# A change to a kernel

A Trainium2 kernel in raw Bass. Each change is traced through the code before it is run; then its result is given, and at the end why.

## The inputs

From the reference program:

~~~python
kernel_name = 'mk_conv_seq_d2_conv_nchw256_1a2510'
~~~

The reference program's inputs, by name, type and shape:

~~~text
x: float32 [8, 256, 56, 56]
L0_conv_theta_w: float32 [128, 256]
L0_conv_theta_b: float32 [128]
L0_conv_phi_w: float32 [128, 256]
L0_conv_phi_b: float32 [128]
L0_conv_g_w: float32 [128, 256]
L0_conv_g_b: float32 [128]
L0_conv_out_w: float32 [256, 128]
L0_conv_out_b: float32 [256]
L0_conv_bn_gamma: float32 [256]
L0_conv_bn_beta: float32 [256]
L0_conv_bn_mean: float32 [256]
L0_conv_bn_var: float32 [256]
L1_conv_ln_g: float32 [256]
L1_conv_ln_b: float32 [256]
L1_conv_skip_scale: float32 [1]
L1_conv_proj_W: float32 [256, 256]
L1_conv_proj_b: float32 [256]
L1_conv_in_W: float32 [64, 128]
L1_conv_conv_W: float32 [128, 1, 3, 3]
L1_conv_conv_b: float32 [128]
L1_conv_x_proj_W: float32 [4, 36, 128]
L1_conv_dt_W: float32 [4, 128, 4]
L1_conv_dt_b: float32 [4, 128]
L1_conv_A_logs: float32 [512, 16]
L1_conv_Ds: float32 [512]
L1_conv_onorm_g: float32 [128]
L1_conv_onorm_b: float32 [128]
L1_conv_out_W: float32 [128, 64]
~~~

## The kernel

This version passes the check below. Parts that the changes do not touch are left out, as marked.

~~~python
from contextlib import ExitStack
import concourse.bass as bass
from concourse import mybir
F32 = mybir.dt.float32
BF16 = mybir.dt.bfloat16
ALU = mybir.AluOpType
ACT = mybir.ActivationFunctionType
AX = mybir.AxisListType.X
P = 128
B, C, H, W = 8, 256, 56, 56
L = H * W
CH = 8 * W
NC = L // CH
HP, WP = H + 2, W + 2
LP = HP * WP
DI = 128
DM = 64
BR = C // DM
K, N, R = 4, 16, 4
NT = C // P
MT = 112
NM = L // MT
UNITS = B * BR
PAIRS = N // 2
ROUNDS = K * NC
EPS = 1e-5
SMALL = 2.0 ** -8
COLS = ["theta_b", "phi_b", "g_b", "conv_b", "onorm_g", "onorm_b", "skip", "eps", "small"]
COL = {n: i for i, n in enumerate(COLS)}
NCOLS = len(COLS)
for _name, _width in (("out_b", NT), ("gamma", NT), ("beta", NT), ("mean", NT), ("var", NT), ("ln_g", NT),
                      ("ln_b", NT), ("proj_b", NT), ("dt_b", K), ("Ds", K), ("A_logs", K * N)):
    COL[_name] = NCOLS
    NCOLS += _width
TABLES = "natural_log_exp_and_others"
ORDER = [0, 2, 1, 3]
def done(rate, t, i=0):
    return t * rate + (rate + i + 1)
def build(nc, d):
    with ExitStack() as top:
        def sem(name):
            return top.enter_context(nc.semaphore(name))
        def sb(name, shape, dt=F32, scope=top):
            return scope.enter_context(nc.sbuf_tensor(name, shape, dt))
        cols = sb("cols", [P, NCOLS])
        ident = sb("ident", [P, P])
        ones = sb("ones", [P, P])
        ones_di = sb("ones_di", [P, P])
        ones_c = sb("ones_c", [P, P])
        ones3 = sb("ones3", [3, MT], BF16)
        neg_conv_b = sb("neg_conv_b", [P, 1])
        A = sb("A", [P, K * N])
        Ds_sum = sb("Ds_sum", [P, 1])
        dt_shift = sb("dt_shift", [P, K])
        ln_small = sb("ln_small", [P, 2])
        bn_scale = sb("bn_scale", [P, NT])
        bn_shift = sb("bn_shift", [P, NT])
        def col(name, i=0):
            return cols[:, COL[name] + i:COL[name] + i + 1]
        loaded = sem("loaded")
# ... lines 61 to 65 left out
        def passing(eng, name):
            eng.sem_inc(passed[name], 1)
        def rated(name, rate):
            credit[name] = (sem(name), rate)
            return credit[name][0]
# ... lines 71 to 78 left out
        with ExitStack() as s:
# ... lines 80 to 85 left out
            pw = s.enter_context(nc.psum_tensor("pw", [P, K, P], F32))
# ... lines 87 to 127 left out
            h_s = rated("h_s", N)
            c_mm = rated("c_mm", PAIRS)
            p_s = rated("p_s", PAIRS)
            y_mm = rated("y_mm", PAIRS)
            yev = rated("yev", 1)
            bc_mm = rated("bc_mm", 1)
            bc_hi = rated("bc_hi", 1)
            bc_r = rated("bc_r", 1)
            bc_mid = rated("bc_mid", 1)
            bc_lo = rated("bc_lo", 1)
            dt_mm = rated("dt_mm", 1)
            dt_abs = rated("dt_abs", 1)
            dt_relu = rated("dt_relu", 1)
            dt_e = rated("dt_e", 1)
            dt_c = rated("dt_c", 2)
            dt_s = rated("dt_s", 2)
            dt_p = rated("dt_p", 1)
            dt_d = rated("dt_d", 2)
# ... lines 146 to 180 left out
            def _(sp):
                for dst, src in ((cols[:], d["cols"]), (ident[:], d["ident"]), (sel[:], d["sel"]),
                                 (xp[:], d["xp"]), (xdt[:], d["xdt"]), (dtw[:], d["dtw"]),
                                 (inw[:], d["inw2"]), (taps[:], d["taps"]), (w_out[:], d["out_W"]),
                                 (w_proj[:], d["proj_W"].rearrange("(t p) o -> p t o", p=P)),
                                 (w_thph[:], d["thph"].rearrange("(t p) a o -> p t a o", p=P)),
                                 (w_o[:], d["w_o"])):
                    sp.dma_start(dst, src).then_inc(loaded, 16)
            @block.gpsimd
            def _(pool):
                pool.memset(ones[:], 1.0)
                pool.memset(ones_di[:], 1.0 / DI)
                pool.memset(ones_c[:], 1.0 / C)
                pool.memset(ones3[:], 1.0)
                for s_, rate in credit.values():
                    pool.sem_inc(s_, rate)
            @block.tensor
            def _(pe):
                pe.wait_ge(loaded, 16 * 12)
                for k in range(K):
                    mm = pe.matmul(pw[:, k, :], xdt[:, k, :], dtw[:, k, :], start=True, stop=True)
                mm.then_inc(made_pe, 1)
            @block.scalar
            def _(act):
                act.preload_act_table_set(TABLES)
                act.wait_ge(loaded, 16 * 12)
                act.activation(A[:], cols[:, COL["A_logs"]:COL["A_logs"] + K * N], ACT.Exp)\
                   .then_inc(made_act, 1)
                act.activation(tmp[:, 0:NT], cols[:, COL["var"]:COL["var"] + NT], ACT.Ln, bias=col("eps"))\
                   .then_inc(made_act, 1)
                act.activation(ln_small[:, 0:1], col("small"), ACT.Ln, bias=1.0).then_inc(made_act, 1)
                act.wait_ge(made_act, 3)
                act.activation(tmp[:, 2:2 + NT], tmp[:, 0:NT], ACT.Exp, scale=-0.5).then_inc(made_act, 1)
            @block.vector
            def _(dve):
                step = [0]
                def chained(ins):
                    step[0] += 1
                    ins.then_inc(made, 1)
                    dve.wait_ge(made, step[0])
# ... lines 221 to 224 left out
                for j in range(6):
                    dve.tensor_tensor(w_conv[:, j, :], inw[:], taps[:, j, :], ALU.mult)
                dve.tensor_scalar(neg_conv_b[:], col("conv_b"), -1.0, None, ALU.mult)
                chained(dve.tensor_reduce(Ds_sum[:], cols[:, COL["Ds"]:COL["Ds"] + K], AX, ALU.add))
                dve.wait_ge(made_act, 4)
                chained(dve.tensor_scalar(ln_small[:, 1:2], ln_small[:, 0:1], -1.0, None, ALU.mult))
                chained(dve.tensor_scalar(dt_shift[:], cols[:, COL["dt_b"]:COL["dt_b"] + K], ln_small[:, 0:1],
                                          None, ALU.subtract))
                chained(dve.tensor_scalar(A[:], A[:], -1.0, None, ALU.mult))
                g0, b0, m0, o0 = (COL[n] for n in ("gamma", "beta", "mean", "out_b"))
                chained(dve.tensor_tensor(bn_scale[:], cols[:, g0:g0 + NT], tmp[:, 2:2 + NT], ALU.mult))
                chained(dve.tensor_tensor(bn_shift[:], cols[:, o0:o0 + NT], cols[:, m0:m0 + NT], ALU.subtract))
                chained(dve.tensor_tensor(bn_shift[:], bn_shift[:], bn_scale[:], ALU.mult))
                chained(dve.tensor_tensor(bn_shift[:], bn_shift[:], cols[:, b0:b0 + NT], ALU.add))
                dve.wait_ge(made_pe, 1)
                chained(dve.tensor_copy(w_dt[:], pw[:]))
        with ExitStack() as s:
# ... lines 242 to 262 left out
            pp = s.enter_context(nc.psum_tensor("pp", [P, 8, 512], F32))
# ... lines 264 to 285 left out
            def _(pe):
                def scores_t(b, c, m):
                    pe.wait_ge(ex, done(NM, b * NC + c, m - 4))
                    pe.matmul(pp[0:MT, m % 4, 0:CH], ph[:, m * MT:(m + 1) * MT], th[:, bass.ds(c * CH, CH)],
                              start=True, stop=False)
                    pe.matmul(pp[0:MT, m % 4, 0:CH], ones3[:], nrow[:, bass.ds(c * CH, CH)],
                              start=False, stop=True).then_inc(st_mm, 1)
                def weigh(g, m):
                    pe.wait_ge(ex, done(NM, g, m))
                    if m == 0:
                        pe.wait_ge(t0_s, done(1, g - 1))
                    pe.matmul(T, gT[:, m, :], pex[:, m % 4, :], start=(m == 0), stop=(m == NM - 1))\
                      .then_inc(av, 1)
                def chain(g, step):
# ... lines 300 to 311 left out
                    if step == 10:
                        pe.wait_ge(sq_s, done(1, g))
                        pe.matmul(M1, ones_c[:], sq[:, 0, :], start=True, stop=False)
                        pe.matmul(M1, ones_c[:], sq[:, 1, :], start=False, stop=True).then_inc(var_mm, 1)
                def chunk(b, c, chained):
                    g = b * NC + c
                    for m in range(NM + 2):
                        if m < NM:
                            scores_t(b, c, m)
                        if chained:
                            chain(g - 1, m)
                        if m >= 2:
                            weigh(g, m - 2)
# ... lines 325 to 402 left out
                def chunk(b, c, chained):
                    g = b * NC + c
                    for m in range(NM):
                        act.wait_ge(st_mm, done(NM, g, m))
                        act.wait_ge(av, done(NM, g, m - 4))
                        act.wait_ge(acc_s, done(NM, g, m - 4))
                        act.activation(pex[:, m % 4, :], pp[0:MT, m % 4, 0:CH], ACT.Exp, scale=scale)\
                           .then_inc(ex, 1)
                        if chained:
                            chain(g - 1, c - 1, m)
# ... lines 413 to 430 left out
            def _(pool):
                with pool.Fori(0, B * NC) as g:
                    pool.wait_ge(rs_s, done(1, g))
                    pool.wait_ge(xn_s, done(1, g - 1))
                    for t in range(NT):
                        ins = pool.tensor_tensor(xh[:, t, :], xc[:, t, :], rs[:], ALU.mult)
                    ins.then_inc(xh_s, 1)
            @block.vector
            def _(dve):
# ... lines 440 to 457 left out
                def chunk(b, c, chained):
                    g = b * NC + c
                    for m in range(NM):
                        dve.wait_ge(ex, done(NM, g, m))
                        if m == 0:
                            dve.wait_ge(den_mm, done(1, g - 1))
                            dve.tensor_copy(acc[:], pex[:, 0, :]).then_inc(acc_s, 1)
                        else:
                            dve.wait_ge(acc_s, done(NM, g, m - 1))
                            dve.tensor_tensor(acc[:], acc[:], pex[:, m % 4, :], ALU.add).then_inc(acc_s, 1)
                        if chained:
                            chain(g - 1, m)
                with dve.Fori(0, B) as b:
                    with dve.Fori(0, NC) as c:
                        dve.wait_ge(ph_mm, done(1, b * NC + c))
                        dve.tensor_scalar(ph[:, bass.ds(c * CH, CH)], pp[:, 1, 0:CH], col("phi_b"), None,
                                          ALU.add).then_inc(ph_ev, 1)
                    with dve.Fori(0, NC) as c:
                        for j in range(7):
                            dve.wait_ge(s_mm, done(7, b * NC + c, j))
                            bank = 4 * (j % 2)
                            dve.tensor_reduce(mx[:, bass.ds(c, 1), 4 * j:4 * j + 4].rearrange("p a n -> p (a n)"),
                                              pp[0:MT, bank:bank + 4, 0:CH], AX, ALU.max).then_inc(s_max, 1)
                    dve.wait_ge(s_max, done(7, b * NC + (NC - 1), 6))
                    dve.tensor_reduce(mxr[:], mx[:].rearrange("p c n -> p n c"), AX, ALU.max).then_inc(mx_red, 1)
                    dve.wait_ge(mx_t, done(1, b))
                    dve.wait_ge(a_nm, 48 * b)
                    mt = pp[0:NM, 5, 0:MT]
                    dve.tensor_scalar(nh[:, 0, :], mt, -1.0, None, ALU.mult).then_inc(nm_sp, 1)
                    dve.wait_ge(nm_sp, done(5, b, 0))
                    dve.scalar_tensor_tensor(nr[:, 0, :], mt, -1.0, nh[:, 0, :], ALU.mult, ALU.subtract)\
# ... lines 489 to 491 left out
                    dve.wait_ge(nm_sp, done(5, b, 2))
                    dve.tensor_tensor(nr[:, 1, :], nr[:, 0, :], nh[:, 1, :], ALU.subtract).then_inc(nm_sp, 1)
                    dve.wait_ge(nm_sp, done(5, b, 3))
                    dve.tensor_copy(nh[:, 2, :], nr[:, 1, :]).then_inc(nm_sp, 1)
# ... lines 496 to 500 left out
        with ExitStack() as s:
# ... lines 502 to 507 left out
            bc3 = sb("bc3", [P, 2, CH], BF16, scope=s)
            bcr = sb("bcr", [P, CH], scope=s)
# ... lines 510 to 512 left out
            dr = sb("dr", [P, CH], scope=s)
# ... lines 514 to 525 left out
            e_ps = s.enter_context(nc.psum_tensor("e_ps", [P, 2, 512], F32))
            b_ps = s.enter_context(nc.psum_tensor("b_ps", [P, 2, 512], F32))
            c_ps = s.enter_context(nc.psum_tensor("c_ps", [P, 2, 512], F32))
            y_ps = s.enter_context(nc.psum_tensor("y_ps", [P, 512], F32))
            m_ps = s.enter_context(nc.psum_tensor("m_ps", [P, 512], F32))
            Y, M = y_ps[:, 0:CH], m_ps[:, 0:CH]
            block = s.enter_context(nc.Block())
            def natural(q, c):
                return c if q in (0, 1) else NC - 1 - c
            def source(q, c):
                return (xN if q in (0, 2) else xT)[:, bass.ds(natural(q, c) * CH, CH)]
            def sections(eng, body):
                with eng.Fori(0, UNITS) as u:
                    for i, q in enumerate(ORDER):
                        with eng.Fori(0, NC // 2) as c2:
                            for a in (0, 1):
                                c = c2 * 2 + a
                                body(u, u * ROUNDS + c + i * NC, (i * NC + a) % 2, q, c, q, c + 1, i)
                        body(u, u * ROUNDS + (i + 1) * NC - 1, (i * NC + NC - 1) % 2, q, NC - 1,
                             ORDER[(i + 1) % K], 0, i)
            @block.sync
            def _(sp):
                def load_conv(u):
                    src = d["xn"][bass.ds(u * DM, DM)]
                    sp.dma_start(xc_pad[0:DM, :], src).then_inc(c_load, 16)
                    sp.dma_start(xc_pad[DM:P, 0:LP - 1], src[:, 1:LP]).then_inc(c_load, 16)
                def store_tail(u):
                    for c in range(NC):
                        sp.wait_ge(l_bo, done(1, u * NC + c))
                        sp.dma_start(d["bo"][bass.ds(u * DM, DM), c * CH:(c + 1) * CH], bo[:, c % 2, :])\
                          .then_inc(b_store, 16)
# ... lines 557 to 570 left out
            def _(pe):
                def b_pair(t, s, par):
                    pe.wait_ge(b_cp, done(8, t, s - 1))
                    n = 2 * (s % 8)
                    pe.matmul(b_ps[:, 0, 0:CH], sel[:, n, :], bc3[:, par, :], start=True, stop=True)
                    pe.matmul(b_ps[:, 1, 0:CH], sel[:, n + 1, :], bc3[:, par, :], start=True, stop=True)\
                      .then_inc(b_mm, 1)
                def c_pair(t, s, par):
                    pe.wait_ge(p_s, done(8, t, s - 1))
                    n = N + 2 * (s % 8)
                    pe.matmul(c_ps[:, 0, 0:CH], sel[:, n, :], bc3[:, par, :], start=True, stop=True)
                    pe.matmul(c_ps[:, 1, 0:CH], sel[:, n + 1, :], bc3[:, par, :], start=True, stop=True)\
                      .then_inc(c_mm, 1)
                def y_sum(t, s):
                    pe.wait_ge(p_s, done(8, t, s))
                    if s == 0:
                        pe.wait_ge(yev, done(1, t - 1))
                    for i in (0, 1):
                        mm = pe.matmul(Y, ident[:], prod[:, s % 2, i, :], start=(s == 0 and i == 0),
                                       stop=(s == PAIRS - 1 and i == 1))
                    mm.then_inc(y_mm, 1)
                def prep_bc(t, q, c):
                    pe.wait_ge(dt_relu, done(1, t - 1))
                    pe.wait_ge(dt_abs, done(1, t - 1))
                    pe.matmul(M, w_bc[:, q, :], source(q, c), start=True, stop=True).then_inc(bc_mm, 1)
                def prep_dt(t, q, c):
                    pe.wait_ge(bc_hi, done(1, t))
                    pe.wait_ge(bc_r, done(1, t))
                    pe.matmul(M, w_dt[:, q, :], source(q, c), start=True, stop=True).then_inc(dt_mm, 1)
                def m_free(t):
                    if t is not None:
                        pe.wait_ge(dt_relu, done(1, t))
                        pe.wait_ge(dt_abs, done(1, t))
                def conv(v, c, part, t=None):
                    rows = xc_pad[:].rearrange("p (h w) -> p h w", w=WP)
                    for j in part:
                        if j == 0:
                            m_free(t)
                            pe.wait_ge(cv_e, done(1, v - 1))
                        dy, dx = j % 3, 0 if j < 3 else 2
                        mm = pe.matmul(M, w_conv[:, j, :], rows[:, bass.ds(c * 8 + dy, 8), dx:dx + W],
                                       start=(j == 0), stop=(j == 5))
                        if j == 5:
                            mm.then_inc(cv_mm, 1)
                def tail_mean(v, c, t=None):
                    m_free(t)
                    pe.wait_ge(l_yc, done(1, v - 1))
                    pe.matmul(M, ones_di[:], ya[:, bass.ds(c * CH, CH)], start=True, stop=True)\
                      .then_inc(l_mean, 1)
                def tail_var(v, t=None):
                    m_free(t)
                    pe.wait_ge(l_ln, done(1, v - 1))
                    pe.wait_ge(l_sq, done(1, v))
                    pe.matmul(M, ones_di[:], ysq[:], start=True, stop=True).then_inc(l_var, 1)
                def tail_out(v, t=None):
                    m_free(t)
                    pe.wait_ge(l_bo, done(1, v - 1))
                    pe.wait_ge(l_yg, done(1, v))
                    pe.matmul(m_ps[0:DM, 0:CH], w_out[:], yg[:], start=True, stop=True).then_inc(l_out, 1)
                def body(u, t, par, q, c, nq, n_c, sec):
                    last = isinstance(c, int)
                    v, v1 = u * NC, (u + 1) * NC
                    for s in range(1, 9):
                        if s == 7:
                            pe.wait_ge(bc_lo, done(1, t + 1))
                        b_pair(t, s + 1, par if s < 7 else 1 - par)
                        y_sum(t, s - 1)
                        c_pair(t, s, par if s < 8 else 1 - par)
                        if s == 1:
                            if sec == 0:
                                pe.wait_ge(l_yc, done(1, v + c - 1))
                                pe.wait_ge(l_bo, done(1, v - 1))
                                pe.wait_ge(x_s, done(1, v + (NC - 1)))
                            if sec == 1:
                                pe.wait_ge(l_ln, done(1, v + c - 1))
                                pe.wait_ge(l_yc, done(1, v + (NC - 1)))
                                if last:
                                    pe.wait_ge(xt_s, done(1, v + (NC - 2)))
                            if sec == 2:
                                pe.wait_ge(cv_e, done(1, v1 + c - 1))
                                pe.wait_ge(l_ln, done(1, v + (NC - 1)))
                                pe.wait_ge(xt_s, done(1, v + (NC - 1)))
                            if sec == 3:
                                pe.wait_ge(l_bo, done(1, v + c - 1))
                                pe.wait_ge(cv_e, done(1, v1 + (NC - 1)))
                                if last:
                                    pe.wait_ge(x_s, done(1, v1 + (NC - 2)))
                            prep_bc(t + 1, nq, n_c)
                        if s == 2:
                            prep_dt(t + 1, nq, n_c)
                        if s == 5 and sec == 0:
                            tail_mean(v + c, c, t + 1)
                        if s == 5 and sec == 1:
                            tail_var(v + c, t + 1)
                        if s == 5 and sec == 3:
                            tail_out(v + c, t + 1)
                        if s in (5, 6, 7) and sec == 2:
                            conv(v1 + c, c, (2 * (s - 5), 2 * (s - 5) + 1), t + 1)
# ... lines 669 to 673 left out
                pe.wait_ge(x_s, done(1, NC - 1))
                prep_bc(0, ORDER[0], 0)
                prep_dt(0, ORDER[0], 0)
                pe.wait_ge(bc_lo, done(1, 0))
                b_pair(-1, 8, 0)
                b_pair(-1, 9, 0)
                c_pair(-1, 8, 0)
                with pe.Fori(0, UNITS) as u:
                    for i, q in enumerate(ORDER):
                        if i == 2:
                            pe.wait_ge(c_load, 32 * u + 64)
                            passing(pe, "pe")
                        with pe.Fori(0, NC // 2) as c2:
# ... lines 687 to 701 left out
            def _(act):
                act.preload_act_table_set(TABLES)
                def b_copy(t, s):
                    act.wait_ge(b_mm, done(8, t, s))
                    act.wait_ge(dbu_s, done(8, t, s - 4))
                    act.copy(bs[:, s % 4, :, :], b_ps[:, :, 0:CH]).then_inc(b_cp, 1)
                def decay(t, s, q, par):
                    for i in (0, 1):
                        n = 2 * (s % 8) + i
                        act.wait_ge(h_s, done(16, t, 2 * s + i - 2))
                        act.activation(e_ps[:, n % 2, 0:CH], dl[:, par, :], ACT.Exp,
                                       scale=A[:, q * N + n:q * N + n + 1]).then_inc(e_s, 1)
                def prep(t, q, par, s):
                    if s == 1:
                        act.wait_ge(bc_mm, done(1, t))
                        act.wait_ge(c_mm, done(8, t - 2, 7))
                        act.copy(bc3[:, par, :], M).then_inc(bc_hi, 1)
                    if s == 2:
                        act.wait_ge(bc_r, done(1, t))
                        act.copy(bc3[64:P, par, :], bcr[64:P, :]).then_inc(bc_mid, 1)
                    if s == 3:
                        act.wait_ge(dt_mm, done(1, t))
                        act.activation(da[:], M, ACT.Abs, bias=col("dt_b", q)).then_inc(dt_abs, 1)
                        act.wait_ge(dt_abs, done(1, t))
                        act.activation(da[:], da[:], ACT.Exp, scale=-1.0).then_inc(dt_e, 1)
                    if s == 5:
                        act.wait_ge(dt_c, done(2, t, 1))
                        act.activation(da[:], dw[:], ACT.Exp, scale=-0.5).then_inc(dt_s, 1)
                        act.activation(dn[:], dq[:], ACT.Ln, bias=1.0).then_inc(dt_s, 1)
                def conv(v, c):
                    at = bass.ds(c * CH, CH)
                    act.wait_ge(cv_mm, done(1, v))
                    passing(act, "act")
                    act.activation(xN[:, at], M, ACT.Identity, bias=col("conv_b")).then_inc(cv_u, 1)
                    act.activation(sg[:, at], M, ACT.Exp, bias=neg_conv_b[:], scale=-1.0).then_inc(cv_e, 1)
                    act.wait_ge(cv_e, done(1, v))
                    passing(act, "act")
                    act.activation(sg[:, at], sg[:, at], ACT.Ln, bias=1.0).then_inc(cv_l, 1)
                    act.wait_ge(cv_l, done(1, v))
                    passing(act, "act")
                    act.activation(sg[:, at], sg[:, at], ACT.Exp, scale=-1.0).then_inc(cv_s, 1)
                def tail_sq(v, c):
                    act.wait_ge(l_yc, done(1, v))
                    act.wait_ge(l_var, done(1, v - 1))
                    passing(act, "act")
                    act.activation(ysq[:], yc[:, bass.ds(c * CH, CH)], ACT.Square).then_inc(l_sq, 1)
                def tail_rs(v):
                    act.wait_ge(l_var, done(1, v))
                    act.wait_ge(l_yn, done(1, v - 1))
                    act.activation(yrs[:], M, ACT.Ln, bias=col("eps")).then_inc(l_ln, 1)
                    act.wait_ge(l_ln, done(1, v))
                    act.activation(yrs[:], yrs[:], ACT.Exp, scale=-0.5).then_inc(l_rs, 1)
                def tail_affine(v, c):
                    act.wait_ge(l_yn, done(1, v))
                    act.wait_ge(l_out, done(1, v - 1))
                    passing(act, "act")
                    act.activation(yg[:], yc[:, bass.ds(c * CH, CH)], ACT.Identity, bias=col("onorm_b"),
                                   scale=col("onorm_g")).then_inc(l_yg, 1)
                def transpose_x(c):
                    passing(act, "act")
                    act.copy(xT[:, bass.ds(c * CH, CH)].rearrange("p (w h) -> p w h", h=H),
                             xN[:].rearrange("p (h w) -> p w h", w=W)[:, bass.ds(c * 8, 8), :]).then_inc(xt_s, 1)
                def body(u, t, par, q, c, nq, n_c, sec):
                    for s in range(1, 9):
                        if s == 8:
                            act.wait_ge(dt_d, done(2, t + 1, 1))
                        decay(t, s, q if s < 8 else nq, par if s < 8 else 1 - par)
                        b_copy(t, s + 1)
                        if sec == 1 and s == 1:
                            transpose_x(c)
                        prep(t + 1, nq, 1 - par, s)
                        if sec == 1 and s == 2:
                            tail_sq(u * NC + c, c)
                        if sec == 1 and s == 7:
                            tail_rs(u * NC + c)
                        if sec == 2 and s == 8:
                            conv((u + 1) * NC + c, c)
                        if sec == 3 and s == 2:
                            tail_affine(u * NC + c, c)
                with act.Fori(0, NC) as c:
                    conv(c, c)
                for s in (1, 2, 3, 5):
                    prep(0, ORDER[0], 0, s)
                act.wait_ge(dt_d, done(2, 0, 1))
                b_copy(-1, 8)
                decay(-1, 8, ORDER[0], 0)
                b_copy(-1, 9)
                sections(act, body)
                with act.Fori(0, NC) as c:
                    tail_sq(c + UNITS * NC, c)
                    tail_rs(c + UNITS * NC)
                with act.Fori(0, NC) as c:
                    tail_affine(c + UNITS * NC, c)
            @block.gpsimd
            def _(pool):
                def delta_b_u(t, s, par):
                    pool.wait_ge(b_cp, done(8, t, s))
                    pool.wait_ge(h_s, done(16, t, 2 * (s - 4) + 1))
                    pool.tensor_tensor(dbu[:, s % 4, :, :], bs[:, s % 4, :, :],
                                       du[:, par:par + 1, :].to_broadcast([P, 2, CH]), ALU.mult).then_inc(dbu_s, 1)
                def prep(t, q, c, par, s):
                    if s == 6:
                        pool.wait_ge(dt_s, done(2, t, 1))
                        pool.tensor_tensor(dw[:], dw[:], da[:], ALU.mult).then_inc(dt_p, 1)
                        pool.tensor_tensor(dn[:], dn[:], dr[:], ALU.add).then_inc(dt_d, 1)
                        pool.wait_ge(dt_d, done(2, t, 0))
                        pool.wait_ge(e_s, done(16, t - 2, 15))
                        pool.tensor_tensor(dl[:, par, :], dn[:], dw[:], ALU.add).then_inc(dt_d, 1)
                        pool.wait_ge(dt_d, done(2, t, 1))
                        passing(pool, "pool")
                        pool.tensor_tensor(du[:, par, :], dl[:, par, :], source(q, c), ALU.mult).then_inc(dt_u, 1)
                def silu(v, c):
                    at = bass.ds(c * CH, CH)
                    pool.wait_ge(cv_s, done(1, v))
                    passing(pool, "pool")
                    pool.tensor_tensor(xN[:, at], xN[:, at], sg[:, at], ALU.mult).then_inc(x_s, 1)
                def tail_norm(v, c):
                    at = bass.ds(c * CH, CH)
                    pool.wait_ge(l_rs, done(1, v))
                    passing(pool, "pool")
                    pool.tensor_tensor(yc[:, at], yc[:, at], yrs[:], ALU.mult).then_inc(l_yn, 1)
                def body(u, t, par, q, c, nq, n_c, sec):
                    for s in range(1, 9):
                        if s == 7:
                            pool.wait_ge(dt_u, done(1, t + 1))
                        delta_b_u(t, s + 1, par if s < 7 else 1 - par)
                        if sec == 1 and s == 6:
                            pool.wait_ge(xt_s, done(1, u * NC + c))
                        if sec == 3 and s == 6:
                            pool.wait_ge(x_s, done(1, (u + 1) * NC + c))
                        prep(t + 1, nq, n_c, 1 - par, s)
                        if sec == 1 and s == 8:
                            tail_norm(u * NC + c, c)
                        if sec == 3 and s == 2:
                            silu((u + 1) * NC + c, c)
                with pool.Fori(0, NC) as c:
                    silu(c, c)
                pool.wait_ge(x_s, done(1, NC - 1))
                prep(0, ORDER[0], 0, 0, 6)
                pool.wait_ge(dt_u, done(1, 0))
                delta_b_u(-1, 8, 0)
                delta_b_u(-1, 9, 0)
                sections(pool, body)
                with pool.Fori(0, NC) as c:
                    tail_norm(c + UNITS * NC, c)
            @block.vector
            def _(dve):
                def scan(t, s, i, q, first):
                    n = 2 * (s % 8) + i
                    dve.wait_ge(e_s, done(16, t, 2 * s + i))
                    if i == 0:
                        dve.wait_ge(dbu_s, done(8, t, s))
                    a, b, o = e_ps[:, n % 2, 0:CH], dbu[:, s % 4, i, :], h[:, n, :]
                    last = CH - 1
                    if q >= 2:
                        a, b, o, last = a[:, ::-1], b[:, ::-1], o[:, ::-1], 0
                    dve.tensor_tensor_scan(o, a, b, 0.0 if first else h[:, n, last:last + 1],
                                           ALU.mult, ALU.add).then_inc(h_s, 1)
                def product(t, s):
                    dve.wait_ge(c_mm, done(8, t, s))
                    dve.wait_ge(h_s, done(16, t, 2 * s + 1))
                    dve.wait_ge(y_mm, done(8, t, s - 2))
                    n = 2 * (s % 8)
                    dve.tensor_tensor(prod[:, s % 2, :, :], h[:, n:n + 2, :], c_ps[:, :, 0:CH], ALU.mult)\
                       .then_inc(p_s, 1)
                def prep(t, q, par, s):
                    if s == 1:
                        dve.wait_ge(bc_hi, done(1, t))
                        dve.tensor_tensor(bcr[64:P, :], m_ps[64:P, 0:CH], bc3[64:P, par, :], ALU.subtract)\
                           .then_inc(bc_r, 1)
                    if s == 3:
                        dve.wait_ge(bc_mid, done(1, t))
                        dve.tensor_tensor(bc3[96:P, par, :], bcr[96:P, :], bc3[96:P, par, :], ALU.subtract)\
                           .then_inc(bc_lo, 1)
                        dve.wait_ge(dt_abs, done(1, t))
                        dve.tensor_scalar(dr[:], M, dt_shift[:, q:q + 1], ln_small[:, 1:2], ALU.add, ALU.max)\
                           .then_inc(dt_relu, 1)
                    if s == 4:
                        dve.wait_ge(dt_e, done(1, t))
                        dve.tensor_scalar(dq[:], da[:], SMALL, None, ALU.max).then_inc(dt_c, 1)
                        dve.tensor_scalar(dw[:], da[:], SMALL, None, ALU.min).then_inc(dt_c, 1)
                def add_y(t, q, c):
                    dve.wait_ge(y_mm, done(8, t, 7))
                    passing(dve, "dve")
                    p = natural(q, c)
                    if q in (0, 2):
                        to, y = ya[:, bass.ds(p * CH, CH)], Y
                    else:
                        to = ya[:].rearrange("p (h w) -> p w h", w=W)[:, bass.ds(p * 8, 8), :]
                        y = Y.rearrange("p (w h) -> p w h", h=H)
                    if q == 0:
                        ins = dve.scalar_tensor_tensor(to, source(q, c), Ds_sum[:], y, ALU.mult, ALU.add)
                    else:
                        ins = dve.tensor_tensor(to, to, y, ALU.add)
                    ins.then_inc(yev, 1)
                def tail_centre(v, c):
                    at = bass.ds(c * CH, CH)
                    dve.wait_ge(l_mean, done(1, v))
                    dve.tensor_tensor(yc[:, at], ya[:, at], M, ALU.subtract).then_inc(l_yc, 1)
                def add_skip(v, c, slot):
                    dve.wait_ge(l_out, done(1, v))
                    dve.wait_ge(b_store, 16 * v)
                    skip = xs_pad[:].rearrange("p (h w) -> p h w", w=WP)[:, bass.ds(c * 8 + 1, 8), 1:1 + W]
                    dve.scalar_tensor_tensor(bo[:, slot, :].rearrange("p (h w) -> p h w", w=W), skip,
                                             cols[0:DM, COL["skip"]:COL["skip"] + 1],
                                             m_ps[0:DM, 0:CH].rearrange("p (h w) -> p h w", w=W),
                                             ALU.mult, ALU.add).then_inc(l_bo, 1)
                def body(u, t, par, q, c, nq, n_c, sec):
                    last = isinstance(c, int)
                    for s in range(1, 9):
                        sq_, first = (q, False) if s < 8 else (nq, last)
                        scan(t, s, 0, sq_, first)
                        if s < 8:
                            product(t, s - 1)
                        scan(t, s, 1, sq_, first)
                        if s == 7:
                            product(t, 7)
                            if last:
                                edge = CH - 1 if nq < 2 else 0
                                dve.wait_ge(p_s, done(8, t, 7))
                                dve.memset(h[:, 2:N, edge:edge + 1], 0.0).then_inc(h_zero, 1)
                        if s == 8 and last:
                            dve.wait_ge(h_zero, done(K, u, sec))
                        prep(t + 1, nq, 1 - par, s)
                        if sec == 0 and s == 6:
                            tail_centre(u * NC + c, c)
                        if sec == 3 and s == 7:
                            add_skip(u * NC + c, c, (par + 1) % 2)
                    add_y(t, q, c)
                dve.memset(xc_pad[DM:P, LP - 1:LP], 0.0)
                dve.memset(h[:], 0.0)
                dve.memset(ya[:], 0.0).then_inc(zeroed, 1)
                dve.wait_ge(zeroed, 2)
                for s in (1, 3, 4):
                    prep(0, ORDER[0], 0, s)
                scan(-1, 8, 0, ORDER[0], True)
                scan(-1, 8, 1, ORDER[0], True)
                with dve.Fori(0, UNITS) as u:
                    for i, q in enumerate(ORDER):
                        if i == 3:
# ... lines 942 to 954 left out
        with ExitStack() as s:
# ... lines 956 to 961 left out
            fp = s.enter_context(nc.psum_tensor("fp", [P, 8, 512], F32))
# ... lines 963 to 966 left out
            G = 2 * NC
            def turns(eng, first, second):
                first(0, 0, 0, 0, 0)
                with eng.Fori(0, B // 2) as b2:
                    for j in range(G):
                        n = j + 1
                        nb = (b2 * 2 + n // NC) % B if n == G else b2 * 2 + n // NC
                        first(b2 * G + n, n % 2, b2 * NC + n // 2, nb, n % NC)
                        second(b2 * G + j, j % 2, b2 * NC + j // 2, b2 * 2 + j // NC, j % NC)
            @block.sync
            def _(sp):
                def first(g, p, i, b, c):
                    if not isinstance(g, int):
                        sp.wait_ge(f_cen, done(1, g - 2))
                    sp.dma_start(xb[:, p, :, :], d["bo"][bass.ds(b * C + DM, C), c * CH:(c + 1) * CH]
                                 .rearrange("(t p) l -> p t l", p=P)).then_inc(f_load[p], 16)
                def second(g, p, i, b, c):
                    sp.wait_ge(f_oa, done(1, g))
                    sp.wait_ge(f_ov, done(1, g))
                    sp.dma_start(d["out"][bass.ds(b, 1), :, c * CH:(c + 1) * CH]
                                 .rearrange("a (t p) l -> p (a t) l", p=P), f_o[:, p, :, :]).then_inc(f_store[p], 16)
# ... lines 988 to 993 left out
                def first(g, p, i, b, c):
                    pe.wait_ge(f_load[p], 16 * i + 16)
                    for t in range(NT):
                        mm = pe.matmul(mean(p), ones_c[:], xb[:, p, t, :], start=(t == 0), stop=(t == NT - 1))
                    mm.then_inc(f_mean, 1)
                def second(g, p, i, b, c):
                    pe.wait_ge(f_sqr, done(1, g))
                    for t in range(NT):
                        mm = pe.matmul(var(p), ones_c[:], f_sq[:, t, :], start=(t == 0), stop=(t == NT - 1))
                    mm.then_inc(f_var, 1)
                    pe.wait_ge(f_aff, done(1, g))
                    for o in range(NT):
                        for t in range(NT):
                            mm = pe.matmul(res(p, o), w_proj[:, t, o * P:(o + 1) * P], f_xn[:, p, t, :],
                                           start=(t == 0), stop=(t == NT - 1))
                    mm.then_inc(f_mm, 1)
                turns(pe, first, second)
            @block.vector
            def _(dve):
                def first(g, p, i, b, c):
                    dve.wait_ge(f_mean, done(1, g))
                    for t in range(NT):
                        ins = dve.tensor_tensor(f_xc[:, p, t, :], xb[:, p, t, :], mean(p), ALU.subtract)
                    ins.then_inc(f_cen, 1)
                def second(g, p, i, b, c):
                    dve.wait_ge(f_mm, done(1, g))
                    dve.wait_ge(f_store[p], 16 * i)
                    dve.tensor_scalar(f_o[:, p, 1, :], res(p, 1), col("proj_b", 1), None, ALU.add)\
                       .then_inc(f_ov, 1)
                turns(dve, first, second)
            @block.scalar
            def _(act):
                act.preload_act_table_set(TABLES)
                def first(g, p, i, b, c):
                    pass
                def second(g, p, i, b, c):
                    act.wait_ge(f_cen, done(1, g))
                    act.activation(f_sq[:], f_xc[:, p, :, :], ACT.Square).then_inc(f_sqr, 1)
                    act.wait_ge(f_var, done(1, g))
                    act.activation(f_rs[:, p, :], var(p), ACT.Ln, bias=col("eps")).then_inc(f_ln, 1)
                    act.wait_ge(f_ln, done(1, g))
                    act.activation(f_rs[:, p, :], f_rs[:, p, :], ACT.Exp, scale=-0.5).then_inc(f_rsd, 1)
# ... lines 1036 to 1046 left out
            def _(pool):
                with pool.Fori(0, B * NC // 2) as g2:
                    for p in (0, 1):
                        g = g2 * 2 + p
                        pool.wait_ge(f_rsd, done(1, g))
                        pool.wait_ge(f_mm, done(1, g - 2))
                        for t in range(NT):
                            ins = pool.tensor_tensor(f_xn[:, p, t, :], f_xc[:, p, t, :], f_rs[:, p, :], ALU.mult)
                        ins.then_inc(f_nrm, 1)
def kernel(**inputs):
# ... lines 1057 to 1061 left out
    def tiles(v):
        return np.asarray(v, f).reshape(-1, P).T
# ... lines 1064 to 1098 left out
    d = {n[3:]: nc.dram_tensor(n, v.shape, mybir.dt.from_np(v.dtype), kind="ExternalInput").ap()
         for n, v in arrays.items()}
    d["xn"] = nc.dram_tensor("scratch_xn", (B * C, LP), F32, kind="Internal").ap()
    d["bo"] = nc.dram_tensor("scratch_bo", ((UNITS + 1) * DM, L), F32, kind="Internal").ap()
    d["out"] = nc.dram_tensor("out", (B, C, L), F32, kind="ExternalOutput").ap()
# ... lines 1104 to 1107 left out
~~~

## The check

Each version is built for the chip and then run in the instruction-level simulator with its race detector on. The run must end, and the outputs must be finite and agree with the reference within bounds. A version can fail by a data race, a semaphore race, a deadlock, NaN or inf, wrong values, a read of memory that it has not written, or a refusal by the build. The simulator fills memory that was never written with NaN and refuses most reads of bytes that still belong to an earlier tile. The race detector takes semaphore waits and drains, with what follows from them, as order. Queue order serves between TensorE's matmuls and transposes, except in the row-tile case below; on another engine it does not order a compute instruction's write after an earlier compute instruction's read, whatever the distance. It also counts as data races, when nothing orders them, two engines on one PSUM bank and 32-partition quadrant, reads included; two matmuls from different row tiles of one tiling mode into one bank and quadrant; and two Pool instructions in which different Q7 cores both read or both write the same 16 partitions, the cores being counted from each operand's start partition. A wait on an engine's compute instruction covers its earlier compute instructions. Most reads of SBUF or PSUM bytes last written under another tensor's name are refused, padding included.

## Change 1, to the kernel above

~~~diff
--- before.py
+++ after.py
@@ -51,7 +51,6 @@
         neg_conv_b = sb("neg_conv_b", [P, 1])
         A = sb("A", [P, K * N])
         Ds_sum = sb("Ds_sum", [P, 1])
-        dt_shift = sb("dt_shift", [P, K])
         ln_small = sb("ln_small", [P, 2])
         bn_scale = sb("bn_scale", [P, NT])
         bn_shift = sb("bn_shift", [P, NT])
@@ -131,11 +130,13 @@
             y_mm = rated("y_mm", PAIRS)
             yev = rated("yev", 1)
             bc_mm = rated("bc_mm", 1)
+            bc_f = rated("bc_f", 1)
             bc_hi = rated("bc_hi", 1)
             bc_r = rated("bc_r", 1)
             bc_mid = rated("bc_mid", 1)
             bc_lo = rated("bc_lo", 1)
             dt_mm = rated("dt_mm", 1)
+            dt_x = rated("dt_x", 1)
             dt_abs = rated("dt_abs", 1)
             dt_relu = rated("dt_relu", 1)
             dt_e = rated("dt_e", 1)
@@ -228,8 +229,6 @@
                 chained(dve.tensor_reduce(Ds_sum[:], cols[:, COL["Ds"]:COL["Ds"] + K], AX, ALU.add))
                 dve.wait_ge(made_act, 4)
                 chained(dve.tensor_scalar(ln_small[:, 1:2], ln_small[:, 0:1], -1.0, None, ALU.mult))
-                chained(dve.tensor_scalar(dt_shift[:], cols[:, COL["dt_b"]:COL["dt_b"] + K], ln_small[:, 0:1],
-                                          None, ALU.subtract))
                 chained(dve.tensor_scalar(A[:], A[:], -1.0, None, ALU.mult))
                 g0, b0, m0, o0 = (COL[n] for n in ("gamma", "beta", "mean", "out_b"))
                 chained(dve.tensor_tensor(bn_scale[:], cols[:, g0:g0 + NT], tmp[:, 2:2 + NT], ALU.mult))
@@ -590,17 +589,14 @@
                                        stop=(s == PAIRS - 1 and i == 1))
                     mm.then_inc(y_mm, 1)
                 def prep_bc(t, q, c):
-                    pe.wait_ge(dt_relu, done(1, t - 1))
-                    pe.wait_ge(dt_abs, done(1, t - 1))
+                    pe.wait_ge(dt_x, done(1, t - 1))
                     pe.matmul(M, w_bc[:, q, :], source(q, c), start=True, stop=True).then_inc(bc_mm, 1)
                 def prep_dt(t, q, c):
-                    pe.wait_ge(bc_hi, done(1, t))
-                    pe.wait_ge(bc_r, done(1, t))
+                    pe.wait_ge(bc_f, done(1, t))
                     pe.matmul(M, w_dt[:, q, :], source(q, c), start=True, stop=True).then_inc(dt_mm, 1)
                 def m_free(t):
                     if t is not None:
-                        pe.wait_ge(dt_relu, done(1, t))
-                        pe.wait_ge(dt_abs, done(1, t))
+                        pe.wait_ge(dt_x, done(1, t))
                 def conv(v, c, part, t=None):
                     rows = xc_pad[:].rearrange("p (h w) -> p h w", w=WP)
                     for j in part:
@@ -631,11 +627,14 @@
                     last = isinstance(c, int)
                     v, v1 = u * NC, (u + 1) * NC
                     for s in range(1, 9):
-                        if s == 7:
+                        if s == 6:
                             pe.wait_ge(bc_lo, done(1, t + 1))
-                        b_pair(t, s + 1, par if s < 7 else 1 - par)
-                        y_sum(t, s - 1)
+                        if s == 8:
+                            y_sum(t, 7)
+                        b_pair(t, s + 2, par if s < 6 else 1 - par)
                         c_pair(t, s, par if s < 8 else 1 - par)
+                        if s < 8:
+                            y_sum(t, s - 1)
                         if s == 1:
                             if sec == 0:
                                 pe.wait_ge(l_yc, done(1, v + c - 1))
@@ -677,6 +676,7 @@
                 pe.wait_ge(bc_lo, done(1, 0))
                 b_pair(-1, 8, 0)
                 b_pair(-1, 9, 0)
+                b_pair(-1, 10, 0)
                 c_pair(-1, 8, 0)
                 with pe.Fori(0, UNITS) as u:
                     for i, q in enumerate(ORDER):
@@ -712,18 +712,21 @@
                         act.activation(e_ps[:, n % 2, 0:CH], dl[:, par, :], ACT.Exp,
                                        scale=A[:, q * N + n:q * N + n + 1]).then_inc(e_s, 1)
                 def prep(t, q, par, s):
-                    if s == 1:
+                    if s == 2:
                         act.wait_ge(bc_mm, done(1, t))
+                        act.copy(bcr[:], M).then_inc(bc_f, 1)
                         act.wait_ge(c_mm, done(8, t - 2, 7))
-                        act.copy(bc3[:, par, :], M).then_inc(bc_hi, 1)
-                    if s == 2:
-                        act.wait_ge(bc_r, done(1, t))
-                        act.copy(bc3[64:P, par, :], bcr[64:P, :]).then_inc(bc_mid, 1)
+                        act.wait_ge(bc_f, done(1, t))
+                        act.copy(bc3[:, par, :], bcr[:]).then_inc(bc_hi, 1)
                     if s == 3:
                         act.wait_ge(dt_mm, done(1, t))
                         act.activation(da[:], M, ACT.Abs, bias=col("dt_b", q)).then_inc(dt_abs, 1)
+                        act.activation(dr[:], M, ACT.Identity, bias=col("dt_b", q)).then_inc(dt_x, 1)
                         act.wait_ge(dt_abs, done(1, t))
                         act.activation(da[:], da[:], ACT.Exp, scale=-1.0).then_inc(dt_e, 1)
+                    if s == 4:
+                        act.wait_ge(bc_r, done(1, t))
+                        act.copy(bc3[64:P, par, :], bcr[64:P, :]).then_inc(bc_mid, 1)
                     if s == 5:
                         act.wait_ge(dt_c, done(2, t, 1))
                         act.activation(da[:], dw[:], ACT.Exp, scale=-0.5).then_inc(dt_s, 1)
@@ -766,7 +769,7 @@
                         if s == 8:
                             act.wait_ge(dt_d, done(2, t + 1, 1))
                         decay(t, s, q if s < 8 else nq, par if s < 8 else 1 - par)
-                        b_copy(t, s + 1)
+                        b_copy(t, s + 2)
                         if sec == 1 and s == 1:
                             transpose_x(c)
                         prep(t + 1, nq, 1 - par, s)
@@ -780,12 +783,13 @@
                             tail_affine(u * NC + c, c)
                 with act.Fori(0, NC) as c:
                     conv(c, c)
-                for s in (1, 2, 3, 5):
+                for s in (2, 3, 4, 5):
                     prep(0, ORDER[0], 0, s)
                 act.wait_ge(dt_d, done(2, 0, 1))
                 b_copy(-1, 8)
                 decay(-1, 8, ORDER[0], 0)
                 b_copy(-1, 9)
+                b_copy(-1, 10)
                 sections(act, body)
                 with act.Fori(0, NC) as c:
                     tail_sq(c + UNITS * NC, c)
@@ -800,7 +804,7 @@
                     pool.tensor_tensor(dbu[:, s % 4, :, :], bs[:, s % 4, :, :],
                                        du[:, par:par + 1, :].to_broadcast([P, 2, CH]), ALU.mult).then_inc(dbu_s, 1)
                 def prep(t, q, c, par, s):
-                    if s == 6:
+                    if s == 5:
                         pool.wait_ge(dt_s, done(2, t, 1))
                         pool.tensor_tensor(dw[:], dw[:], da[:], ALU.mult).then_inc(dt_p, 1)
                         pool.tensor_tensor(dn[:], dn[:], dr[:], ALU.add).then_inc(dt_d, 1)
@@ -822,12 +826,12 @@
                     pool.tensor_tensor(yc[:, at], yc[:, at], yrs[:], ALU.mult).then_inc(l_yn, 1)
                 def body(u, t, par, q, c, nq, n_c, sec):
                     for s in range(1, 9):
-                        if s == 7:
+                        if s == 6:
                             pool.wait_ge(dt_u, done(1, t + 1))
-                        delta_b_u(t, s + 1, par if s < 7 else 1 - par)
-                        if sec == 1 and s == 6:
+                        delta_b_u(t, s + 2, par if s < 6 else 1 - par)
+                        if sec == 1 and s == 5:
                             pool.wait_ge(xt_s, done(1, u * NC + c))
-                        if sec == 3 and s == 6:
+                        if sec == 3 and s == 5:
                             pool.wait_ge(x_s, done(1, (u + 1) * NC + c))
                         prep(t + 1, nq, n_c, 1 - par, s)
                         if sec == 1 and s == 8:
@@ -837,10 +841,11 @@
                 with pool.Fori(0, NC) as c:
                     silu(c, c)
                 pool.wait_ge(x_s, done(1, NC - 1))
-                prep(0, ORDER[0], 0, 0, 6)
+                prep(0, ORDER[0], 0, 0, 5)
                 pool.wait_ge(dt_u, done(1, 0))
                 delta_b_u(-1, 8, 0)
                 delta_b_u(-1, 9, 0)
+                delta_b_u(-1, 10, 0)
                 sections(pool, body)
                 with pool.Fori(0, NC) as c:
                     tail_norm(c + UNITS * NC, c)
@@ -865,21 +870,20 @@
                     dve.tensor_tensor(prod[:, s % 2, :, :], h[:, n:n + 2, :], c_ps[:, :, 0:CH], ALU.mult)\
                        .then_inc(p_s, 1)
                 def prep(t, q, par, s):
-                    if s == 1:
+                    if s == 3:
                         dve.wait_ge(bc_hi, done(1, t))
-                        dve.tensor_tensor(bcr[64:P, :], m_ps[64:P, 0:CH], bc3[64:P, par, :], ALU.subtract)\
+                        dve.tensor_tensor(bcr[64:P, :], bcr[64:P, :], bc3[64:P, par, :], ALU.subtract)\
                            .then_inc(bc_r, 1)
-                    if s == 3:
-                        dve.wait_ge(bc_mid, done(1, t))
-                        dve.tensor_tensor(bc3[96:P, par, :], bcr[96:P, :], bc3[96:P, par, :], ALU.subtract)\
-                           .then_inc(bc_lo, 1)
-                        dve.wait_ge(dt_abs, done(1, t))
-                        dve.tensor_scalar(dr[:], M, dt_shift[:, q:q + 1], ln_small[:, 1:2], ALU.add, ALU.max)\
-                           .then_inc(dt_relu, 1)
                     if s == 4:
                         dve.wait_ge(dt_e, done(1, t))
                         dve.tensor_scalar(dq[:], da[:], SMALL, None, ALU.max).then_inc(dt_c, 1)
                         dve.tensor_scalar(dw[:], da[:], SMALL, None, ALU.min).then_inc(dt_c, 1)
+                        dve.tensor_scalar(dr[:], dr[:], ln_small[:, 0:1], ln_small[:, 1:2], ALU.subtract, ALU.max)\
+                           .then_inc(dt_relu, 1)
+                    if s == 5:
+                        dve.wait_ge(bc_mid, done(1, t))
+                        dve.tensor_tensor(bc3[96:P, par, :], bcr[96:P, :], bc3[96:P, par, :], ALU.subtract)\
+                           .then_inc(bc_lo, 1)
                 def add_y(t, q, c):
                     dve.wait_ge(y_mm, done(8, t, 7))
                     passing(dve, "dve")
@@ -932,7 +936,7 @@
                 dve.memset(h[:], 0.0)
                 dve.memset(ya[:], 0.0).then_inc(zeroed, 1)
                 dve.wait_ge(zeroed, 2)
-                for s in (1, 3, 4):
+                for s in (3, 4, 5):
                     prep(0, ORDER[0], 0, s)
                 scan(-1, 8, 0, ORDER[0], True)
                 scan(-1, 8, 1, ORDER[0], True)
~~~

### Trace

1. The diff, in order.
- `dt_shift` (SBUF, [P, K]) and its setup `tensor_scalar` go.
- Two new semaphores at rate 1: `bc_f` and `dt_x`.
- PE `prep_bc`, `m_free`: the `dt_relu` and `dt_abs` waits become `dt_x`. `prep_dt`: the `bc_hi` and `bc_r` waits become `bc_f`. All guard bank M.
- PE body: `bc_lo` wait at s == 6; `b_pair(t, s + 2)`; `c_pair` before `y_sum` for s < 8, `y_sum(t, 7)` first at s = 8. The prologue gains `b_pair(-1, 10, 0)`.
- ACT `prep`: at s = 2 it copies M to `bcr` (`bc_f`), then `bcr` to `bc3` (`bc_hi`); at s = 3 it adds `dr` from M (`dt_x`); `bc_mid` moves to s = 4. `b_copy(t, s + 2)`; prologue stages become 2, 3, 4, 5.
- Pool: `prep` at s = 5, the `dt_u` wait at 6, `delta_b_u(t, s + 2)`, and an extra prologue call.
- DVE `prep`: `bc_r` at s = 3 reads `bcr` instead of PSUM; `dr` becomes an in-place update at s = 4, after the two `dt_c` operations; `bc_lo` at s = 5.

2. Removed setup. `dt_shift` was `dt_b - ln_small[0]`. The new `dr` is M + `dt_b` on ACT, then `ALU.subtract` of `ln_small[:, 0:1]` and `ALU.max` with `ln_small[:, 1:2]`. The value is the same: max(M + dt_b - ln_small0, -ln_small0). Both scalar operands are fp32 [P, 1] columns of one dtype, which the engine accepts. No printed line still names `dt_shift`.

3. Bank M in PSUM. Does any engine still read M when PE overwrites it? For round t the readers are now ACT only: `act.copy(bcr[:], M).then_inc(bc_f, 1)`, the Abs, and `act.activation(dr[:], M, ACT.Identity, ...).then_inc(dt_x, 1)`. `prep_dt` waits `bc_f` done(1, t), so the first read is over. The next `prep_bc` and the tails wait `dt_x`; the Abs precedes it on ACT, and a wait on an engine's compute instruction covers its earlier compute instructions. The DVE no longer reads M in `prep`, so the bank is guarded.

4. `bcr` and `bc3`. The full [P, CH] `bcr` is written by ACT at stage 2 of t+1. Its earlier readers are the ACT `bc_mid` copy and the DVE `bc_lo` subtraction of t. PE waits `bc_lo` done(1, t) in body t-1 at s = 6 (in the prologue for t = 0), then issues `prep_bc(t+1)`, whose `bc_mm` ACT awaits. The DVE waited `bc_mid` before `bc_lo`, so both reads come first. Within the round, `bc_f` orders the copy before `bc_hi`, `bc_hi` orders it before the in-place `bc_r`, and `bc_r` before `bc_mid`. For `bc3[:, 1-par]`, ACT preparing t+1 waits `c_mm` done(8, t-1, 7); every `b_pair` of that slot (up to index 7, issued at s = 5) precedes it on PE. That closes.

5. The lookahead of two. Slots by hand at s = 1: `b_pair(t, 3)` waits `b_cp(t, 2)`, and the prologue's copies reach index 10 of t = -1, which is index 2 of t = 0. `b_copy(t, 3)` waits `dbu_s(t, -1)`, the last reader of `bs` slot 3. `delta_b_u(t, 3)` waits `h_s(t, 2*(3-4)+1 = -1)`, the scan that read `dbu` slot 3 four indices earlier. At s = 6 the index is 8 and the parity flips to `1 - par`, as `par if s < 6 else 1 - par` says. At s = 8 the index is 10, matching the prologue pattern.

6. Can it deadlock? PE at s = 6 needs `bc_lo(t+1)`, which the DVE issues at its s = 5 after `bc_mid` (ACT s = 4) after `bc_r` (DVE s = 3) after `bc_hi` (ACT s = 2). `bc_hi` needs `bc_mm` from PE s = 1. The DVE at s = 5 needs `dbu_s(t, 5)`, `e_s(t, 11)` and `c_mm(t, 4)`, all issued before PE's s = 6. For the new PE order, `c_pair(t, s)` waits `p_s(t, s-1)`, and `product(t, s-1)` needs `c_mm(t, s-1)` and `y_mm(t, s-3)`, both from earlier PE steps. At s = 8, `y_sum(t, 7)` needs `p_s(t, 7)`, given at DVE s = 7 after `c_mm(t, 7)`. No cycle shows in the printed lines.

7. `dl`, `du`, `dn`, `dw` with Pool `prep` one step earlier. `dl` waits `e_s` done(16, t - 2, 15) inside `prep`, the last decay on that parity. The `du` write follows `dt_d` done(2, t, 1), a Pool instruction later than the old `du` readers, so they are covered. ACT's next `dn` and `dr` writes follow its s = 8 wait on `dt_d(.., 1)`. Those are ordered.

8. `dr` within a round. Writers are ACT (`dt_x`), then the DVE in place (`dt_relu`); the reader is Pool `pool.tensor_tensor(dn[:], dn[:], dr[:], ALU.add)`. The DVE waits `dt_e`, later on ACT than `dt_x`, so the first edge holds. What orders the DVE update before the Pool read? Pool waits only `dt_s` done(2, t, 1). ACT gives that after `act.wait_ge(dt_c, done(2, t, 1))`. The second `dt_c` increment belongs to `dve.tensor_scalar(dw[:], da[:], SMALL, None, ALU.min)`, and the `dr` update is issued after it. Formerly the `dr` write was at stage 3, before `dt_c`, so the same wait covered it; now it does not.

9. Does another path cover it? With the PE waits gone, no printed line waits `dt_relu`. Take the prologue, t = 0: Pool has waited `x_s` and `dt_s` only. With the credit of 2, `dt_c` reaches 4 after `dw`; ACT runs Exp and Ln, `dt_s` reaches 4, and Pool may go. ACT's other waits on the DVE are `bc_r` (stage 3, earlier). In a middle round at s = 5, Pool has `h_s(t, 7)` from `delta_b_u(t, 7)`. ACT has `h_s(t, 9)` from `decay(t, 5)`, that is scan(t, 4, 1). The DVE issues scan(t, 4, 1) before `prep` stage 4. PE's newest `p_s` reaching ACT through `b_mm(t, 7)` is index 3, also before it. None of these reaches the `dr` update. Pool's printed block is complete, so no unseen Pool wait is involved.

10. Timing may well give the right value, since two ACT operations and a Pool multiply come between. The detector judges by order, though, and a DVE write and a Pool read of all of `dr` have no ordering semaphore. The Trainium skill's architecture overview says engines run in parallel and synchronise only through semaphores.

11. Weighing. Bank M, `bcr`, `bc3`, the slot rotation and liveness close. The unordered `dr` pair exists on every schedule and is met already in the third section's prologue. The forecast is a data race on `dr` between the DVE `dt_relu` write and the Pool `dn + dr` read.

Verdict before the run: it fails with a data race (chance of passing: 4 in 100).

### Result

The version failed with a data race.

~~~text
RaceCondition: Single-core race (core 0)
READ(dr) without proper synchronization with prior op WRITE(dr) which is DVE instruction #2371, but this READ is only synchronized with DVE instructions through #2370.
Prior Instruction I-7397 : DVE TensorScalarPtr out=[dt.float32@dr_set:[[448, 128], [1, 448]]] in=[dt.float32@dr_set:[[448, 128], [1, 448]], dt.float32@ln_small_set:[[2, 128], [1, 1]], dt.float32@ln_small_set+1:[[2, 128], [1, 1]]] op0=AluOpType.subtract reverse0=False op1=AluOpType.max reverse1=False apply_transpose=False is_tensor_scalar_addr=False is_scalar_tensor_tensor=False is_tensor_tensor_scan=False negate_second_output=False  update:S[dt_relu]++1
Current Instruction I-6072 :  PL TensorTensor out=[dt.float32@dn_set:[[448, 128], [1, 448]]] in=[dt.float32@dn_set:[[448, 128], [1, 448]], dt.float32@dr_set:[[448, 128], [1, 448]]] op=AluOpType.add  update:S[dt_d]++1
~~~

## Trying a fix

Steps 8 and 9 found this: DVE #2371 is the `dt_relu` update of `dr`, #2370 the `dw` operation that `dt_c` and `dt_s` cover. Pool's `dn` addition needs the later increment. A direct `dt_relu` wait there supplies it and keeps the new operation order.

~~~diff
--- before.py
+++ after.py
@@ -808,4 +808,5 @@
                         pool.wait_ge(dt_s, done(2, t, 1))
                         pool.tensor_tensor(dw[:], dw[:], da[:], ALU.mult).then_inc(dt_p, 1)
+                        pool.wait_ge(dt_relu, done(1, t))
                         pool.tensor_tensor(dn[:], dn[:], dr[:], ALU.add).then_inc(dt_d, 1)
                         pool.wait_ge(dt_d, done(2, t, 0))
~~~

The initial credit and one increment per round make `done(1, t)`, which is t + 2, exactly the update of round t. That update follows `dt_e` and needs nothing from the waiting Pool addition, so no cycle arises, in the prologue either. ACT's later `dt_d` wait protects the next `dr` write. The remaining risk is a second fault in the lookahead of two, hidden so far; its printed slots and waits close. Chance of passing: 88 in 100.

The patched version passed the check.

The run confirms that the added wait closes the `dr` race and that no second fault shows under the check; the patched version was not run on a chip. The patch cures the fault: Pool now waits on the `dr` update itself, which the addition needs in any correct order. It gives up no part of the change. Issuing the `dr` update before the `dw` minimum at DVE stage 4 would be another place to mend.

## Why change 1 failed

The deciding rule comes from the check: a wait on an engine's compute instruction covers its earlier compute instructions, not later ones. In the passing kernel the same Pool read was safe because the `dr` write came at stage 3, ahead of both `dt_c` increments. The Trainium skill's architecture overview calls unsynchronised concurrent access to one memory a real hazard; whether Pool would actually read a stale `dr` on a chip was not tried.

The trace in hindsight. Steps 8 and 9 decided it, and their recount holds. Three lists were incomplete. Step 9's "`x_s` and `dt_s` only" omits the `cv_s` wait in `silu`, which ACT gives before its prologue `prep`, so it opens no path to the `dr` update. Step 4's readers of `bcr` omit the `bc_hi` copy and the `bc_r` subtraction, which the `bc_lo` wait also covers. Step 3's "ACT only" holds for the reads of M in `prep`; the DVE still reads M in `tail_centre` and `add_skip`, which PE's waits on `l_yc` and `l_bo` before the next `prep_bc` guard. Step 2's equal value holds only up to fp32 rounding, because `ln_small[:, 0:1]` is now subtracted after M and `dt_b` are added. The message settles the pair on `dr`. The pass of the patched version after one added wait settles, for the checker, the closed doubts on bank M, `bcr`, `bc3`, the slots and deadlock. Step 6 rests on the printed lines alone.

To carry over. When a buffer's write is moved or split so that it is issued after the increment its reader relied on, recount which instruction that reader's wait now covers, and look for another wait, direct or through other engines, that reaches the moved write or a later compute instruction of its engine.
